# A change to a kernel

A Trainium2 kernel in raw Bass. Each change is traced through the code before it is run; then its result is given, and at the end why.

## The kernel

This version passes the check below. Parts that the changes do not touch are left out, as marked.

~~~python
import concourse.bass as bass
from concourse import mybir
from contextlib import ExitStack
class Steps:
    def __init__(self, sem, names):
        self.sem, self.names = sem, names.split()
    def at(self, round_, name=None):
        n = len(self.names) if name is None else self.names.index(name) + 1
        return round_ * len(self.names) + n
def mixed_layer(nc, x, ctx_in, decay, bonus, gate_w, gate_b, ew1, eb1, ew2, eb2, sw1, sb1, sw2, sb2, out):
    f32, f32r, bf16 = mybir.dt.float32, mybir.dt.float32r, mybir.dt.bfloat16
    i32, u32 = mybir.dt.int32, mybir.dt.uint32
    ALU, ACT, AX = mybir.AluOpType, mybir.ActivationFunctionType, mybir.AxisListType
    P = 128
    B, T, D = x.shape
    E, _, HR = ew1.shape
    S_EXP, _, HS = sw1.shape
    GB = 4
    NQ = B // GB
    TT = 32
    TB = T // TT
    NT = NQ * TB
    QT = GB * T
    NTOK = B * T
    KC = D // P
    CB = D // 32
    HC = CB // 2
    CPS = HS // P
    CH = S_EXP * CPS
    NCH = NQ * CH
    RING = 3
    BR = 96
    TPE = NTOK // P
    SLOT_TILES = 2 * NTOK // P + E
    TROWS = E * TPE + SLOT_TILES
# ... lines 36 to 42 left out
    ew1_c = ew1.rearrange("e (k p) h -> e p k h", p=P)
    xn_dram = nc.dram_tensor("xn_rows", (NTOK, D), f32, kind="Internal").ap()
    table_dram = nc.dram_tensor("slot_table", (TROWS * P, 1), i32, kind="Internal").ap()
    y_dram = nc.dram_tensor("expert_rows", (2 * NTOK + SLOT_TILES * P, D), f32, kind="Internal").ap()
    xn_tiles = xn_dram.rearrange("(n p) d -> n p d", p=P)
    table_rows = table_dram.rearrange("(r p) o -> r (p o)", p=P)
    y_quads = y_dram[0:2 * NTOK].rearrange("(j q tb p) d -> j q p tb d", j=2, q=NQ, p=P)
    top = ExitStack()
    with top:
        def sb(name, shape, dt=f32, where=top):
            return where.enter_context(nc.sbuf_tensor(name, shape, dt))
# ... lines 54 to 61 stand in the diff
        ones16 = sb("ones16", [P, E])
        neg_half = sb("neg_half", [P, TB])
        iota_e = sb("iota_e", [P, E])
        ebase = sb("ebase", [P, E])
        thr = sb("thr", [P, TPE])
        iota_p = sb("iota_p", [P, 1])
        tokid = sb("tokid", [P, NT, 2], i32)
        tok_stage = sb("tok_stage", [P, 2], i32)
# ... lines 70 to 72 left out
        gw_f = sb("gw_f", [P, KC, E])
        gw2 = sb("gw2", [P, KC, P], f32r)
        sel = sb("sel", [64, E])
        gb_b = sb("gb_b", [P, E])
        b1_rows = sb("b1_rows", [CH, P])
        b1_col = sb("b1_col", [P, CH])
        eb1_at = sb("eb1_at", [64, P])
        bias_f = sb("bias_f", [BR, D])
        bias_r = sb("bias_r", [BR, D], f32r)
# ... lines 82 to 107 left out
        c_all = sb("c_all", [P, NT, 2])
# ... lines 109 to 118 left out
        shared_mem = ExitStack()
        w1_raw = sb("w1_raw", [P, RING, KC, P], where=shared_mem)
        w2_raw = sb("w2_raw", [P, RING, D], where=shared_mem)
        w1hi = sb("w1hi", [P, RING, KC, P], f32r, shared_mem)
        w1lo = sb("w1lo", [P, RING, KC, P], f32r, shared_mem)
        w2hi = sb("w2hi", [P, RING, D], f32r, shared_mem)
        w2lo = sb("w2lo", [P, RING, D], f32r, shared_mem)
        hf = sb("hf", [P, RING, QT], where=shared_mem)
        hhi = sb("hhi", [P, RING, QT], f32r, shared_mem)
        hlo = sb("hlo", [P, RING, QT], f32r, shared_mem)
        shared_mem.close()
        routed_mem = ExitStack()
        xg = sb("xg", [P, 4, D], where=routed_mem)
        xghi = sb("xghi", [P, 2, KC, P], f32r, routed_mem)
# ... lines 133 to 140 stand in the diff
        ysb = sb("ysb", [P, 4, D], where=routed_mem)
# ... lines 142 to 150 stand in the diff
        wp = sb("wp", [P, CB, TS], where=wkv_mem)
        kp = sb("kp", [P, CB, TS], where=wkv_mem)
        kn = sb("kn", [P, TB, D], where=wkv_mem)
        vin = sb("vin", [P, TB, D], where=wkv_mem)
        vp = sb("vp", [P, CB, T], where=wkv_mem)
        mx = sb("mx", [P, HC, TS], where=wkv_mem)
        ea = sb("ea", [P, HC, TS], where=wkv_mem)
        eb = sb("eb", [P, HC, TS], where=wkv_mem)
        eu = sb("eu", [P, HC, T], where=wkv_mem)
        en = sb("en", [P, HC, T], where=wkv_mem)
        bv = sb("bv", [P, HC, TS], where=wkv_mem)
# ... lines 162 to 169 stand in the diff
        ohT = sb("ohT", [64, P])
        ids_i = sb("ids_i", [P, P], i32)
        ids_f = sb("ids_f", [P, P])
        code = sb("code", [P, P])
        second = sb("second", [P, P])
        pad = sb("pad", [P, P])
        xrow = sb("xrow", [P, P], i32)
# ... lines 177 to 182 left out
        acc = [top.enter_context(nc.psum_tensor(f"acc{i}", [P, D], f32)) for i in range(TB)]
        up = [top.enter_context(nc.psum_tensor(f"up{i}", [P, QT], f32)) for i in range(RING)]
        misc = top.enter_context(nc.psum_tensor("misc", [P, 512], f32))
        CBT0, RANK0 = 128, 256
        t_bank = [misc, up[0]]
        r_bank = [up[1], up[2]]
        y_bank = [acc[0], acc[1]]
        x_in = [sem(f"x_in{q}") for q in range(NQ)]
# ... lines 191 to 200 stand in the diff
        acc_free = sem("acc_free")
        rstd1, rstd2 = sem("rstd1"), sem("rstd2")
        gexp, xhi_ok, cbt_ok = sem("gexp"), sem("xhi_ok"), sem("cbt_ok")
        xT_ps, gate_ps, lg_ps, rank_ps = sem("xT_ps"), sem("gate_ps"), sem("lg_ps"), sem("rank_ps")
        b1_ps, cnt_ps, rv_ps, ids_ps, bs_ps = sem("b1_ps"), sem("cnt_ps"), sem("rv_ps"), sem("ids_ps"), sem("bs_ps")
        b1_ok = sem("b1_ok")
        ln1 = Steps(sem("ln1"), "s0 s1 s2 s3 a0 a1 a2 a3 veps n0 n1 n2 n3 tk tv")
        wscan = sem("wscan")
        wz = Steps(sem("wz"), "wm z z2")
        wkv = Steps(sem("wkv"), "bmul sp sq aq ap den ev num nt nr y")
# ... lines 211 to 218 left out
        con = Steps(sem("con"), "k0 w0 ea eb bv half bias0 ms ones o16 cb0 cb1 cb2 gz wcol ghi glo bhi1 bhi2 blo bhi3")
        pcon = Steps(sem("pcon"), "id0 tri0 sel0 id tri sela selb ie eb thr ip tok dump stage z")
        cph = Steps(sem("cph"), "cnt cmp nt tend fin es ctiles ts trow0 rve trow oh tri")
        tvec = Steps(sem("tvec"), "rvT ohT idf code bs pad second padrow srow xrow yrow")
        pst, cz = sem("pst"), sem("cz")
        rx, rT, rup, ry = sem("rx"), sem("rT"), sem("rup"), sem("ry")
        r1hi, r2hi, rhh, rff, rxh = sem("r1hi"), sem("r2hi"), sem("rhh"), sem("rff"), sem("rxh")
        r1lo, r2lo, rhl, rxl = sem("r1lo"), sem("r2lo"), sem("rhl"), sem("rxl")
        rye = [sem("rye0"), sem("rye1")]
        idx_ok = sem("idx_ok")
        yst = [sem(f"yst{i}") for i in range(4)]
        comb1, comb2s = sem("comb1"), sem("comb2s")
        block = top.enter_context(nc.Block())
        def need(eng, s, value):
            if not isinstance(value, int) or value > 0:
# ... lines 234 to 240 stand in the diff
                step(c0 + j)
                head(j)
            at = c0 + 2
            if q < NQ - 1:
                if q == 0:
                    for s in range(2):
                        for j in range(9):
                            step(at + 9 * s + j)
                            half(s, j)
                else:
                    with eng.Fori(0, 2) as s:
                        for j in range(9):
                            step(at + 9 * s + j, at + j)
                            half(s, j)
                at += 18
                mid()
            if q == 0:
                for j in range(3):
                    step(at + j)
                    tile(0, j)
            with eng.Fori(1 if q == 0 else 0, TB - 1) as tb:
                for j in range(3):
                    step(at + 3 * tb + j, at + j)
                    tile(tb, j)
            at += 3 * (TB - 1)
            for j in range(3):
                step(at + j)
                tile(TB - 1, j)
            at += 3
            if q == NQ - 1:
                for j in range(3):
# ... lines 272 to 303 stand in the diff
            with eng.Fori(0, rounds) as i:
                for j in range(5, 9):
                    one(4 * i + j, j)
            for s in range(5 + 4 * rounds, SLOT_TILES):
                one(s, s)
            if (SLOT_TILES - 1) % 2 == parity:
                y(SLOT_TILES - 1, SLOT_TILES - 1)
# ... lines 311 to 313 left out
        def _(sp):
            def load_quad(q):
                for g in range(GB):
                    sp.dma_start(X2[32 * g:32 * g + 32, q], xq[q, g]).then_inc(x_in[q], 16)
                need(sp, ln1.sem, ln1.at(q - 1) if q else 0)
                for g in range(GB):
                    sp.dma_start(vin[32 * g:32 * g + 32], vq[q, g]).then_inc(v_in, 16)
            def load_w1(c, static, n):
                need(sp, w1_hi, c - 2)
                need(sp, w1_lo, c - 2)
                sp.dma_start(w1_raw[:, static % RING], sw1_c[n // CPS, n % CPS]).then_inc(w1_in[static % RING], 16)
            def load_w2(c, static, n):
                need(sp, w2_hi, c - 2)
                need(sp, w2_lo, c - 2)
                sp.dma_start(w2_raw[:, static % RING], sw2_c[n // CPS, n % CPS]).then_inc(w2_in[static % RING], 16)
            load_quad(0)
            for k, v in ((u_col, bonus), (w_col, decay)):
                for g in range(GB):
                    sp.dma_start(k[32 * g:32 * g + 32], v.rearrange("(b p) -> p b", p=32)).then_inc(uw_in, 16)
            for c in range(RING):
                load_w1(c, c, c)
            sp.dma_start(gw_f[:], gate_w.rearrange("(k p) e -> p k e", p=P)).then_inc(c_in, 16)
            sp.dma_start(gb_b[:], gate_b.rearrange("(o e) -> o e", o=1).broadcast_to([P, E])).then_inc(c_in, 16)
            sp.dma_start(b1_rows[:], sb1.rearrange("s (n h) -> (s n) h", h=P)).then_inc(c_in, 16)
            sp.dma_start(eb1_at[32:32 + E], eb1).then_inc(c_in, 16)
            sp.wait_ge(con.sem, con.at(0, "bias0"))
            for r in range(3):
                sp.dma_start(bias_f[32 * r:32 * r + E], eb2).then_inc(c_in, 16)
                sp.dma_start(bias_f[32 * r + E:32 * r + E + S_EXP], sb2).then_inc(c_in, 16)
            for q in range(NQ):
                if q < NQ - 1:
                    load_quad(q + 1)
                last = q == NQ - 1
                n3 = 9
                c0 = CH * q
# ... lines 349 to 354 stand in the diff
                with sp.Fori(1, n3) as i:
                    for j in range(3):
                        n = 3 * i + j
# ... lines 358 to 386 stand in the diff
            def splits(o, lhs, rhs, start, stop):
                nc.tensor.matmul(o, lhs[0], rhs[0], start=start, stop=False)
                nc.tensor.matmul(o, lhs[0], rhs[1], start=False, stop=False)
                return nc.tensor.matmul(o, lhs[1], rhs[0], start=False, stop=stop)
            def up_product(c, static, q):
                slot, par = static % RING, q % 2
                need(pe, w1_hi, c + 1)
                need(pe, w1_lo, c + 1)
                need(pe, h_hi, c - 2)
                need(pe, h_full, c - 2)
                for k in range(KC):
                    last = splits(up[slot][:], (w1hi[:, slot, k], w1lo[:, slot, k]),
                                  (xhi[:, par, k], xlo[:, par, k]), k == 0, k == KC - 1)
                last.then_inc(up_done, 1)
# ... lines 401 to 403 left out
            class step:
                engine = pe
                def __new__(cls, c, static=None):
                    static = c if static is None else static
                    q, n = static // CH, static % CH
                    slot = static % RING
                    ahead = static + 2
                    if isinstance(c, int) and ahead % CH == 0 and ahead < NCH:
                        block_ready(ahead // CH)
                    if not isinstance(c, int) or ahead < NCH:
                        up_product(c + 2, ahead, ahead // CH)
                    need(pe, w2_hi, c + 1)
                    need(pe, w2_lo, c + 1)
                    need(pe, h_hi, c + 1)
# ... lines 418 to 424 left out
                    need(pe, h_lo, c + 1)
                    for t in range(TB):
                        last = nc.tensor.matmul(acc[t][:], hlo[:, slot, P * t:P * t + P], w2hi[:, slot],
                                                start=False, stop=False)
                    last.then_inc(down_done, 1)
                    if isinstance(c, int) and n == CH - 1:
                        pe.wait_ge(cbt_ok, TB * (q + 1))
                        for t in range(TB):
                            last = nc.tensor.matmul(acc[t][:], cbT[:, t], bias_r[:], start=False, stop=True)
                        last.then_inc(acc_ready, 1)
            def transpose_x(t, rows, bank):
                pe.wait_ge(norm, t + 1)
                for k in range(KC):
                    last = nc.tensor.transpose(bank[:, P * k:P * k + P], rows[:, P * k:P * k + P], ident[:])
                last.then_inc(xT_ps, 1)
            def gate_product(q):
                pe.wait_ge(con.sem, con.at(0))
                block_ready(q)
                for k in range(KC):
                    nc.tensor.matmul(misc[:], gw2[:, k], xhi[:, q % 2, k], start=k == 0, stop=False)
                    last = nc.tensor.matmul(misc[:], gw2[:, k], xlo[:, q % 2, k], start=False, stop=k == KC - 1)
                last.then_inc(gate_ps, 1)
            def gate_transpose(q):
                pe.wait_ge(gsm.sem, gsm.at(q, "parts"))
                for tb in range(TB):
                    last = nc.tensor.matmul(misc[:, E * tb:E * tb + E], lgT[:, P * tb:P * tb + P], sel[:],
                                            start=True, stop=True)
                last.then_inc(lg_ps, 1)
# ... lines 453 to 460 left out
            nc.tensor.transpose(misc[:, 0:CH], b1_rows[:], ident[0:CH, 0:CH]).then_inc(b1_ps, 1)
# ... lines 462 to 468 left out
            for q in range(NQ):
                def head(j, q=q):
                    if j == 0:
                        gate_transpose(q)
                def tile(tb, j, q=q):
                    t = TB * q + tb
                    if j == 0 and q < NQ - 1:
# ... lines 476 to 479 left out
                    if j == 1:
                        if q < NQ - 1:
# ... lines 482 to 488 left out
                def late(j):
# ... lines 490 to 494 left out
                schedule(q, step, head, lambda s, j: None, lambda: None, tile, late)
                if q < NQ - 1:
# ... lines 497 to 505 left out
            def routed_T(s, static):
                i = static % 2
                pe.wait_ge(g_in[static % 4], 16 * ((s - static) // 4 + static // 4 + 1))
                need(pe, rxh, s - 1)
                need(pe, rxl, s - 1)
                for k in range(KC):
                    last = nc.tensor.transpose(t_bank[i][:, P * k:P * k + P], xg[:, static % 4, P * k:P * k + P],
                                               ident[:])
                last.then_inc(rT, 1)
            def routed_up(s, static):
                i = static % 2
                pe.wait_ge(rxh, s + 1)
                pe.wait_ge(rxl, s + 1)
                pe.wait_ge(r1hi, s + 1)
                pe.wait_ge(r1lo, s + 1)
                need(pe, rhh, s - 1)
                need(pe, rff, s - 1)
                for k in range(KC):
                    last = splits(r_bank[i][:, 0:P], (e1hi[:, i, k], e1lo[:, i, k]), (xghi[:, i, k], xglo[:, i, k]),
                                  k == 0, k == KC - 1)
# ... lines 526 to 537 stand in the diff
            routed_up(0, 0)
            NL = SLOT_TILES // 4 - 1
            for s in range(4):
                routed_T(s + 2, s + 2)
                routed_up(s + 1, s + 1)
                routed_down(s, s)
            with pe.Fori(1, NL) as it:
                for j in range(4):
# ... lines 546 to 549 left out
            for s in range(4 * NL, SLOT_TILES):
                if s + 2 < SLOT_TILES:
                    routed_T(s + 2, s + 2)
                if s + 1 < SLOT_TILES:
# ... lines 554 to 556 left out
        def _(act):
            def split_w1(c, static):
                slot = static % RING
                act.wait_ge(w1_in[slot], 16 * uses(c, static))
                need(act, up_done, c - 2)
                nc.scalar.copy(w1hi[:, slot], w1_raw[:, slot]).then_inc(w1_hi, 1)
            class step:
                engine = act
                def __new__(cls, c, static=None):
                    static = c if static is None else static
                    slot, n = static % RING, static % CH
                    cc = c % CH if isinstance(c, int) else c - CH * (static // CH)
                    bias = b1_col[:, bass.ds(cc, 1)]
                    act.wait_ge(b1_ok, 1)
                    act.wait_ge(up_done, c + 1)
                    need(act, down_done, c - 2)
                    nc.scalar.activation(hhi[:, slot], up[slot][:], ACT.Gelu, bias=bias).then_inc(h_hi, 1)
                    act.wait_ge(b1_ok, 1)
                    need(act, h_lo, c - 2)
                    nc.scalar.activation(hf[:, slot], up[slot][:], ACT.Gelu, bias=bias).then_inc(h_full, 1)
                    act.wait_ge(w2_in[slot], 16 * uses(c, static))
                    nc.scalar.copy(w2hi[:, slot], w2_raw[:, slot]).then_inc(w2_hi, 1)
                    if not isinstance(c, int) or c + 3 < NCH:
# ... lines 580 to 596 left out
                act.wait_ge(wkv.sem, wkv.at(r, "den"))
                nc.scalar.activation(en[:], ea[:, :, 1:], ACT.Ln).then_inc(wexp.sem, 1)
                act.wait_ge(wexp.sem, wexp.at(r, "ln"))
                nc.scalar.activation(en[:], en[:], ACT.Exp, scale=-1.0).then_inc(wexp.sem, 1)
            def gate_exp(q):
                act.wait_ge(gsm.sem, gsm.at(q, "sub"))
                nc.scalar.activation(gates[:], gates[:], ACT.Exp).then_inc(gexp, 1)
            def x_hi(t, par, tb, bank):
# ... lines 605 to 610 stand in the diff
                nc.scalar.copy(cbT[:, tb], misc[0:BR, CBT0:CBT0 + P]).then_inc(cbt_ok, 1)
            nc.scalar.preload_act_table_set("natural_log_exp_and_others")
            for c in range(RING):
                split_w1(c, c)
            act.wait_ge(b1_ps, 1)
            nc.scalar.copy(b1_col[:], misc[:, 0:CH]).then_inc(b1_ok, 1)
            act.wait_ge(b1_ok, 1)
            for s in range(2):
# ... lines 619 to 628 left out
            for q in range(NQ):
                def head(j, q=q):
                    if j == 1:
                        gate_exp(q)
                def half(s, j, q=q):
# ... lines 634 to 643 left out
                            wkv_exp(r, name)
                    if j == 6:
                        nc.scalar.preload_act_table_set("natural_log_exp_and_others")
                        wkv_reciprocal(r)
                def tile(tb, j, q=q):
                    if j == 1 and q < NQ - 1:
                        if q:
                            act.wait_ge(up_done, CH * q)
# ... lines 652 to 660 stand in the diff
            act.wait_ge(w2_lo, NCH)
            act.wait_ge(w2_hi, NCH)
            act.wait_ge(h_full, NCH)
            def routed_w1(s, static):
# ... lines 665 to 674 stand in the diff
                need(act, rup, s - 1)
                nc.scalar.copy(xghi[:, i], t_bank[i][:].rearrange("p (k n) -> p k n", k=KC)).then_inc(rxh, 1)
            def routed_h(s, static):
                i = static % 2
                b = bslot[:, bass.ds(s, 1)]
                act.wait_ge(tvec.sem, tvec.at(0))
                act.wait_ge(rup, s + 1)
                need(act, ry, s - 1)
                nc.scalar.activation(rhi[:, i], r_bank[i][:, 0:P], ACT.Gelu, bias=b).then_inc(rhh, 1)
                act.wait_ge(tvec.sem, tvec.at(0))
                need(act, rhl, s - 1)
                nc.scalar.activation(rf[:, i], r_bank[i][:, 0:P], ACT.Gelu, bias=b).then_inc(rff, 1)
            def routed_y(s, static):
                n = static % 4
                act.wait_ge(ry, s + 1)
# ... lines 690 to 696 stand in the diff
            def f(ap):
                return ap.bitcast(f32)
            def split_w1(c, static):
                slot = static % RING
                dve.wait_ge(w1_hi, c + 1)
                dve.wait_ge(w1_in[slot], 16 * uses(c, static))
                need(dve, up_done, c - 2)
                V.tensor_tensor(w1lo[:, slot], w1_raw[:, slot], f(w1hi[:, slot]), ALU.subtract).then_inc(w1_lo, 1)
            class step:
                engine = dve
                def __new__(cls, c, static=None):
# ... lines 708 to 711 left out
                    need(dve, down_done, c - 2)
                    V.tensor_tensor(hlo[:, slot], hf[:, slot], f(hhi[:, slot]), ALU.subtract).then_inc(h_lo, 1)
                    dve.wait_ge(w2_hi, c + 1)
                    dve.wait_ge(w2_in[slot], 16 * uses(c, static))
                    V.tensor_tensor(w2lo[:, slot], w2_raw[:, slot], f(w2hi[:, slot]), ALU.subtract).then_inc(w2_lo, 1)
                    if not isinstance(c, int) or c + 3 < NCH:
# ... lines 718 to 722 left out
            def ln1_stats(q):
# ... lines 724 to 726 left out
                for tb in range(TB):
                    V.bn_stats(st6[:, tb], X2[:, q, tb]).then_inc(ln1.sem, 1)
# ... lines 729 to 733 left out
            def ln1_apply(q):
                dve.wait_ge(rstd1, q + 1)
                if q:
                    dve.wait_ge(xn_out, 16 * TB * q)
                    dve.wait_ge(xT_ps, TB * q)
                for tb in range(TB):
                    V.tensor_scalar(kn[:, tb], X2[:, q, tb], mv[:, tb, 0:1], rstd[:, tb:tb + 1],
                                    ALU.subtract, ALU.mult).then_inc(ln1.sem, 1)
                after(ln1, q, "n3")
# ... lines 743 to 751 left out
            def wkv_scan(q, s):
                cs, r = bass.ds(HC * s, HC), 2 * q + s
# ... lines 754 to 758 left out
            def wkv_z(q, s):
                cs, r = bass.ds(HC * s, HC), 2 * q + s
# ... lines 761 to 765 left out
                V.tensor_tensor(pp[:, :, 1:], kp[:, cs, 1:], qq[:, :, 1:], ALU.subtract).then_inc(wz.sem, 1)
            def wkv_z2(q, s):
                cs, r = bass.ds(HC * s, HC), 2 * q + s
                dve.wait_ge(ku, r + 1)
                after(wz, r, "z")
                V.tensor_tensor(qq[:, :, 1:], ku_sum[:, cs, :], m_prev, ALU.subtract).then_inc(wz.sem, 1)
            def wkv_part(q, s, part):
                r = 2 * q + s
                cs = bass.ds(HC * s, HC)
# ... lines 775 to 817 left out
            def wkv_back(q, s):
                r = 2 * q + s
                after(wkv, r, "y")
                cols = bass.ds(32 * HC * s, 32 * HC)
# ... lines 822 to 824 left out
                V.tensor_tensor(X2[:, q, :, cols], X2[:, q, :, cols], yT, ALU.add)\
                    .then_inc(x2_ok, 1)
            def ln2_quad(q):
                dve.wait_ge(x2_ok, 2 * (q + 1))
                after(ln1, q, "n3")
                for tb in range(TB):
                    V.bn_stats(st6[:, tb], X2[:, q, tb]).then_inc(ln2.sem, 1)
# ... lines 832 to 836 left out
            def ln2_apply(q, tb, t, rows):
                dve.wait_ge(rstd2, q + 1)
                if q:
                    dve.wait_ge(xn_out, 16 * t)
                    dve.wait_ge(xT_ps, t)
                V.tensor_scalar(rows, X2[:, q, tb], mv[:, tb, 0:1],
                                rstd[:, bass.ds(tb, 1)], ALU.subtract, ALU.mult).then_inc(norm, 1)
            def x_lo(tb, par, t, bank):
                dve.wait_ge(xhi_ok, t + 1)
                tok = bass.ds(P * tb, P)
                V.tensor_tensor(xlo[:, par, :, tok], bank[:].rearrange("p (k n) -> p k n", k=KC),
                                f(xhi[:, par, :, tok]), ALU.subtract).then_inc(xlo_ok, 1)
            def spread(col):
                return col.unsqueeze(2).broadcast_to([P, TB, E])
            def gate_parts(q):
                dve.wait_ge(gate_ps, q + 1)
                V.tensor_copy(lgT[:], misc[0:64]).then_inc(gsm.sem, 1)
            def gates_max(q):
# ... lines 855 to 860 left out
                V.tensor_tensor(gates[:], logits[:], spread(gmax[:]), ALU.subtract).then_inc(gsm.sem, 1)
# ... lines 862 to 870 left out
            def route_pick(q, tb, t):
# ... lines 872 to 883 left out
                rdo(V.tensor_copy(c_all[:, t] if isinstance(t, int) else c_all[:, t, :], top8[:, 0:2]))
# ... lines 885 to 890 left out
            def route_combine(t):
# ... lines 892 to 899 left out
                rdo(V.tensor_tensor(cb96[:, 64:64 + E], comb[:], f(chi[:]), ALU.subtract))
            def route_place(t):
                dve.wait_ge(rank_ps, t + 1)
                dve.wait_ge(cbt_ok, t + 1)
                rdo(V.tensor_tensor(rb[:], misc[:, RANK0:RANK0 + E], ebase[:], ALU.add))
                after(rt, t, "rank")
                for j in range(2):
                    rdo(V.tensor_tensor(rsel[:, j], oh[:, j], rb[:], ALU.mult))
                after(rt, t, "m2")
                rdo(V.tensor_reduce(posf[:], rsel[:], AX.X, ALU.add))
                after(rt, t, "pos")
# ... lines 911 to 916 stand in the diff
                    V.tensor_tensor(X2[:, q, t], X2[:, q, t], acc[t][:], ALU.add).then_inc(acc_free, 1)
            const(V.memset(kp[:, :, 0:1], NEG))
            const(V.memset(wp[:, :, 0:1], NEG))
            const(V.memset(ea[:, :, 0:1], 0.0))
            const(V.memset(eb[:, :, 0:1], 0.0))
            const(V.memset(bv[:, :, 0:1], 0.0))
            const(V.memset(neg_half[:], -0.5))
# ... lines 924 to 957 left out
            const(V.tensor_tensor(gw2[:, :, 32:32 + E], gw_f[:], f(gw2[:, :, 0:E]), ALU.subtract))
# ... lines 959 to 969 left out
            const(V.tensor_tensor(bias_r[32:64], bias_f[32:64], f(bias_r[32:64]), ALU.subtract))
            after(con, 0, None)
            for q in range(NQ):
                def head(j, q=q):
                    if j == 0:
# ... lines 975 to 977 left out
                        if q < NQ - 1:
                            ln1_stats(q + 1)
                    else:
                        gates_max(q)
                        if q < NQ - 1:
# ... lines 983 to 986 left out
                def mid(q=q):
                    gates_norm(q)
                    ln2_quad(q + 1)
                def half(s, j, q=q):
                    wkv_part(q + 1, s, j)
                def tile(tb, j, q=q):
                    t = TB * q + tb
                    if j == 0:
                        if q < NQ - 1:
                            ln2_apply(q + 1, tb, t + TB, xt)
                        route_pick(q, tb, t)
                    if j == 1:
                        route_combine(t)
                        if q < NQ - 1:
                            if q:
                                dve.wait_ge(up_done, CH * q)
# ... lines 1003 to 1005 left out
                def late(j):
# ... lines 1007 to 1010 left out
                def slots():
# ... lines 1012 to 1025 left out
                    cdo(V.tensor_tensor(fin_n[:], fin_e[:], nt[:], ALU.mult))
                    after(cph, 0, "ctiles")
                    cdo(V.tensor_reduce(ts[:], fin_n[:], AX.X, ALU.add))
                    cdo(V.scalar_tensor_tensor(out=trow[:], in0=e_s[:], scalar=float(TPE), in1=iota_p[:],
                                               op0=ALU.mult, op1=ALU.add))
                    cdo(V.tensor_scalar(rv[:, 0:1], e_s[:], float(E - 1), None, ALU.min))
                    after(cph, 0, "rve")
                    cdo(V.tensor_tensor(trow[:], trow[:], ts[:], ALU.subtract))
# ... lines 1034 to 1040 stand in the diff
            V.tensor_copy(ohT[32:32 + E], misc[32:32 + E, 0:P]).then_inc(tvec.sem, 1)
            dve.wait_ge(tab_in, 16)
            V.tensor_copy(ids_f[0:SLOT_TILES], ids_i[0:SLOT_TILES]).then_inc(tvec.sem, 1)
            dve.wait_ge(ids_ps, 1)
            dve.wait_ge(bs_ps, 1)
            V.tensor_scalar(code[:], misc[:, P:2 * P], 1.0, None, ALU.subtract).then_inc(tvec.sem, 1)
            V.tensor_copy(bslot[:], misc[:, 2 * P:3 * P]).then_inc(tvec.sem, 1)
            after(tvec, 0, "code")
            V.tensor_scalar(pad[:], code[:], 0.0, None, ALU.is_lt).then_inc(tvec.sem, 1)
            V.tensor_scalar(second[:], code[:], float(NTOK), float(-NTOK), ALU.is_ge, ALU.mult).then_inc(tvec.sem, 1)
            after(tvec, 0, "second")
            V.tensor_tensor(pad[:], pad[:], dump[:], ALU.mult).then_inc(tvec.sem, 1)
            V.tensor_tensor(second[:], second[:], code[:], ALU.add).then_inc(tvec.sem, 1)
            after(tvec, 0, "srow")
# ... lines 1055 to 1078 stand in the diff
                need(dve, rup, s - 1)
                V.tensor_tensor(xglo[:, i], t_bank[i][:].rearrange("p (k n) -> p k n", k=KC), f(xghi[:, i]),
                                ALU.subtract).then_inc(rxl, 1)
                n = static % 4
                V.tensor_copy(idx[:, n:n + 1], xrow[:, bass.ds(s + 4, 1)]).then_inc(idx_ok, 1)
            def routed_h(s, static):
                i = static % 2
                dve.wait_ge(rhh, s + 1)
                dve.wait_ge(rff, s + 1)
                need(dve, ry, s - 1)
                V.tensor_tensor(rlo[:, i], rf[:, i], f(rhi[:, i]), ALU.subtract).then_inc(rhl, 1)
            def routed_y(s, static):
                n = static % 4
                dve.wait_ge(ry, s + 1)
# ... lines 1093 to 1109 stand in the diff
            G = nc.gpsimd
            def const(ins):
                ins.then_inc(pcon.sem, 1)
            const(G.memset(ident[:], 0.0))
            const(G.memset(tri[:], 1.0))
            const(G.memset(sel[:], 0.0))
            pool.wait_ge(pcon.sem, pcon.at(0, "sel0"))
            const(G.affine_select(out=ident[:], in_=ident[:], compare_op=ALU.not_equal, fill=1.0, base=0,
# ... lines 1118 to 1135 left out
            pool.dma_start(table_dram.rearrange("(p n) o -> p (n o)", p=P), zero_i[:]).then_inc(tz, 16)
# ... lines 1137 to 1142 left out
            def key_plus_bonus(q):
                pool.wait_ge(uw_in, 16 * 2 * GB)
                pool.wait_ge(ln1.sem, ln1.at(q, "tk"))
                for s in range(2):
                    cs = bass.ds(HC * s, HC)
                    G.tensor_tensor(ku_sum[:, cs, :], kp[:, cs, 1:], u_col[:, cs].unsqueeze(2).broadcast_to([P, HC, T]),
                                    ALU.add).then_inc(ku, 1)
            def store_rows(t, rows):
                pool.wait_ge(norm, t + 1)
                pool.dma_start(xn_tiles[t], rows).then_inc(xn_out, 16)
            def scatter(t):
                need(pool, scat, 32 * t)
# ... lines 1155 to 1158 left out
                pool.indirect_dma_start(out=table_dram[:, :], out_offset=bass.IndirectOffsetOnAxis(
                    ap=pos_stage[:, 0:1], axis=0), in_=tok_stage[:, 0:1], in_offset=None).then_inc(scat, 16)
                pool.indirect_dma_start(out=table_dram[:, :], out_offset=bass.IndirectOffsetOnAxis(
                    ap=pos_stage[:, 1:2], axis=0), in_=tok_stage[:, 1:2], in_offset=None).then_inc(scat, 16)
            pool.wait_ge(con.sem, con.at(0, "half"))
# ... lines 1164 to 1168 left out
            pool.wait_ge(tz, 16)
            for q in range(NQ):
                if q < NQ - 1:
# ... lines 1172 to 1174 left out
                else:
                    pool.wait_ge(xT_ps, NT)
                    pool.wait_ge(xn_out, 16 * NT)
                    G.memset(rv[:], 0.0).then_inc(cz, 1)
                    G.memset(ids_f[:], 0.0).then_inc(cz, 1)
                def tile(tb):
                    if q < NQ - 1:
# ... lines 1182 to 1185 left out
                with pool.Fori(1 if q == 0 else 0, TB) as tb:
# ... lines 1187 to 1189 left out
            pool.indirect_dma_start(out=ids_i[0:SLOT_TILES, :], out_offset=None, in_=table_rows[:, :],
                                    in_offset=bass.IndirectOffsetOnAxis(ap=trow_i[0:SLOT_TILES, 0:1], axis=0))\
                .then_inc(tab_in, 16)
            pool.wait_ge(tvec.sem, tvec.at(0))
            pool.wait_ge(xn_out, 16 * NT)
            pool.wait_ge(down_done, NCH)
            pool.wait_ge(h_lo, NCH)
            pool.wait_ge(w2_lo, NCH)
            pool.wait_ge(w1_lo, NCH)
            def gather(s, static):
                n = static % 4
                need(pool, rT, s - 3)
                pool.wait_ge(idx_ok, 1 if isinstance(s, int) and s < 4 else s - 2)
                apart(pool)
                pool.indirect_dma_start(out=xg[:, n], out_offset=None, in_=xn_dram[:, :],
                                        in_offset=bass.IndirectOffsetOnAxis(ap=idx[:, n:n + 1], axis=0))\
                    .then_inc(g_in[n], 16)
            def scatter_y(s, static):
                n = static % 4
                pool.wait_ge(rye[static % 2], y_taken(s, static))
# ... lines 1210 to 1228 stand in the diff
def kernel(**inputs):
    import numpy as np
    import concourse.bacc as bacc
    from concourse import mybir as mb
    from concourse.bass_utils import run_bass_kernel_spmd
    nc = bacc.Bacc("TRN2", target_bir_lowering=False, num_devices=1)
    arrays, args = {}, []
# ... lines 1236 to 1245 left out
~~~

## The check

Each version is built for the chip and then run in the instruction-level simulator with its race detector on. The run must end, and the outputs must be finite and agree with the reference within bounds. A version can fail by a data race, a semaphore race, a deadlock, NaN or inf, wrong values, a read of memory that it has not written, or a refusal by the build. The simulator fills memory that was never written with NaN and refuses most reads of bytes that still belong to an earlier tile.

## Change 1, to the kernel above

~~~diff
--- before.py
+++ after.py
@@ -54,8 +54,15 @@
         def sem(name):
             return top.enter_context(nc.semaphore(name))
         X2 = sb("X2", [P, NQ, TB, D])
-        xhi = sb("xhi", [P, 2, KC, QT], f32r)
-        xlo = sb("xlo", [P, 2, KC, QT], f32r)
+        x_mem = ExitStack()
+        xs = sb("xs", [P, 2, 2, KC, QT], f32r, x_mem)
+        x_mem.close()
+        xhi, xlo = xs[:, :, 0], xs[:, :, 1]
+        raw_mem = ExitStack()
+        e2raw = sb("e2raw", [P, E, D], where=raw_mem)
+        raw_mem.close()
+        e2lo = sb("e2lo", [P, E, D], f32r)
+        EH = E // 2
         ident = sb("ident", [P, P])
         tri = sb("tri", [P, P], bf16)
         ones_bf = sb("ones_bf", [P, P], bf16)
@@ -133,8 +140,6 @@
         xglo = sb("xglo", [P, 2, KC, P], f32r, routed_mem)
         e1hi = sb("e1hi", [P, 2, KC, P], f32r, routed_mem)
         e1lo = sb("e1lo", [P, 2, KC, P], f32r, routed_mem)
-        e2hi = sb("e2hi", [P, 2, D], f32r, routed_mem)
-        e2lo = sb("e2lo", [P, 2, D], f32r, routed_mem)
         rf = sb("rf", [P, 2, P], where=routed_mem)
         rhi = sb("rhi", [P, 2, P], f32r, routed_mem)
         rlo = sb("rlo", [P, 2, P], f32r, routed_mem)
@@ -142,9 +147,6 @@
         idx = sb("idx", [P, 4], i32, routed_mem)
         idy = sb("idy", [P, 4], i32, routed_mem)
         routed_mem.close()
-        combine_mem = ExitStack()
-        yg = sb("yg", [P, 2, 2, TB, D], where=combine_mem)
-        combine_mem.close()
         sb("rings", [P, 13824])
         wkv_mem = ExitStack()
         TS = T + 1
@@ -162,8 +164,11 @@
         pp = sb("pp", [P, HC, TS], where=wkv_mem)
         qq = sb("qq", [P, HC, TS], where=wkv_mem)
         wkv_mem.close()
-        ew1_sb = sb("ew1_sb", [P, E, KC, P])
-        ew2_sb = sb("ew2_sb", [P, E, D])
+        weights_mem = ExitStack()
+        ew1_sb = sb("ew1_sb", [P, E, KC, P], where=weights_mem)
+        e2hi = sb("e2hi", [P, E, D], f32r, weights_mem)
+        weights_mem.close()
+        yg = sb("yg", [P, NQ, 2, TB, D])
         cmp = sb("cmp", [P, E, TPE])
         rv = sb("rv", [P, P])
         rvT = sb("rvT", [1, P], i32)
@@ -191,10 +196,10 @@
         v_in, uw_in, c_in = sem("v_in"), sem("uw_in"), sem("c_in")
         w1_in = [sem(f"w1_in{i}") for i in range(RING)]
         w2_in = [sem(f"w2_in{i}") for i in range(RING)]
-        ew_in, xn_out, tz, y_out, out_done = sem("ew_in"), sem("xn_out"), sem("tz"), sem("y_out"), sem("out_done")
+        ew_in, e2_in, xn_out, tz, y_out, out_done = sem("ew_in"), [sem("e2_in0"), sem("e2_in1")], sem("xn_out"), sem("tz"), sem("y_out"), sem("out_done")
         scat, tab_in = sem("scat"), sem("tab_in")
         g_in = [sem(f"g_in{i}") for i in range(4)]
-        yg_in = [sem(f"yg_in{i}") for i in range(2)]
+        yg_in = [[sem(f"yg_in{q}{j}") for j in range(2)] for q in range(NQ)]
         w1_hi, w2_hi, h_hi, h_full = sem("w1_hi"), sem("w2_hi"), sem("h_hi"), sem("h_full")
         w1_lo, w2_lo, h_lo = sem("w1_lo"), sem("w2_lo"), sem("h_lo")
         up_done, down_done, acc_ready = sem("up_done"), sem("down_done"), sem("acc_ready")
@@ -234,7 +239,7 @@
                 eng.wait_ge(s, value)
         def apart(eng):
             eng.nop(nofuse=True)
-        def schedule(q, step, head, half, mid, tile, late=None):
+        def schedule(q, step, head, half, mid, tile, late=None, rest=None):
             eng = step.engine
             c0 = CH * q
             for j in range(2):
@@ -272,32 +277,31 @@
                     step(at + j)
                     late(j)
                 at += 3
-                rest = (c0 + CH - at) // 3
-                with eng.Fori(0, rest - 1) as i:
+                rounds = (c0 + CH - at) // 3 - 1
+                with eng.Fori(0, rounds) as i:
                     for j in range(3):
                         step(at + 3 * i + j, at + j)
-                at += 3 * (rest - 1)
+                        if rest:
+                            rest(i, j)
+                at += 3 * rounds
                 for j in range(3):
                     step(at + j)
                 at += 3
             assert at == c0 + CH
         def uses(c, static):
             return (c - static) // 3 + static // 3 + 1 if not isinstance(c, int) else c // 3 + 1
-        def routed_rounds(eng, w1, x, w2, h, y, parity):
+        def routed_rounds(eng, w1, x, h, y, parity):
             def one(s, static):
                 last = s if isinstance(s, int) else 0
                 h(s, static)
                 if last + 2 < SLOT_TILES:
                     w1(s + 2, static + 2)
                     x(s + 2, static + 2)
-                if last + 1 < SLOT_TILES:
-                    w2(s + 1, static + 1)
                 if (not isinstance(s, int) or s) and (static - 1) % 2 == parity:
                     y(s - 1, static - 1)
             for s in range(2):
                 w1(s, s)
                 x(s, s)
-            w2(0, 0)
             for s in range(5):
                 one(s, s)
             rounds = (SLOT_TILES - 2 - 5) // 4
@@ -349,6 +353,8 @@
                 if last:
                     sp.wait_ge(xT_ps, NT)
                     sp.wait_ge(xn_out, 16 * NT)
+                    sp.wait_ge(up_done, CH * (NQ - 1))
+                    sp.wait_ge(gate_ps, NQ - 1)
                 for n in range(3):
                     load_w2(c0 + n, c0 + n, n)
                     load_w1(c0 + n + 3, c0 + n + 3, n + 3)
@@ -358,29 +364,25 @@
                         load_w2(c0 + n, c0 + j, n)
                         load_w1(c0 + n + 3, c0 + j, n + 3)
                     if last:
-                        sp.dma_start(ew1_sb[:, i], ew1_c[i]).then_inc(ew_in, 16)
-                        sp.dma_start(ew2_sb[:, i], ew2[i]).then_inc(ew_in, 16)
+                        for e in (2 * i - 2, 2 * i - 1):
+                            sp.dma_start(ew1_sb[:, e], ew1_c[e]).then_inc(ew_in, 16)
+                        sp.dma_start(e2raw[:, i - 1], ew2[i - 1]).then_inc(e2_in[0], 16)
                 for n in range(3 * n3, CH):
                     load_w2(c0 + n, c0 + n, n)
                     if c0 + n + 3 < NCH:
                         load_w1(c0 + n + 3, c0 + n + 3, (n + 3) % CH)
-                if last:
-                    for i in [0, *range(n3, E)]:
-                        sp.dma_start(ew1_sb[:, i], ew1_c[i]).then_inc(ew_in, 16)
-                        sp.dma_start(ew2_sb[:, i], ew2[i]).then_inc(ew_in, 16)
+            sp.wait_ge(up_done, NCH)
+            for e in range(EH, E):
+                sp.dma_start(e2raw[:, e], ew2[e]).then_inc(e2_in[1], 16)
             for n in range(4):
                 sp.wait_ge(yst[n], 16 * (SLOT_TILES // 4))
-            def load_rows(q, par):
+            for q in range(NQ):
                 for j in range(2):
-                    sp.dma_start(yg[:, par, j], y_quads[j, q]).then_inc(yg_in[par], 16)
-            for q in range(2):
-                load_rows(q, q)
+                    sp.dma_start(yg[:, q, j], y_quads[j, q]).then_inc(yg_in[q][j], 16)
             for q in range(NQ):
                 sp.wait_ge(comb2s, TB * (q + 1))
                 for g in range(GB):
                     sp.dma_start(outq[q, g], X2[32 * g:32 * g + 32, q]).then_inc(out_done, 16)
-                if q + 2 < NQ:
-                    load_rows(q + 2, q % 2)
             sp.wait_ge(out_done, 16 * GB * NQ)
         @block.tensor
         def _(pe):
@@ -526,12 +528,13 @@
                 last.then_inc(rup, 1)
             def routed_down(s, static):
                 i = static % 2
-                pe.wait_ge(r2hi, s + 1)
-                pe.wait_ge(r2lo, s + 1)
+                e = pe.value_load(rvT[0:1, bass.ds(s, 1)], min_val=0, max_val=E - 1)
                 pe.wait_ge(rhh, s + 1)
                 pe.wait_ge(rhl, s + 1)
                 need(pe, rye[i], y_taken(s, static) - 1)
-                splits(y_bank[i][:], (rhi[:, i], rlo[:, i]), (e2hi[:, i], e2lo[:, i]), True, True).then_inc(ry, 1)
+                splits(y_bank[i][:], (rhi[:, i], rlo[:, i]), (e2hi[:, e], e2lo[:, e]), True, True).then_inc(ry, 1)
+            pe.wait_ge(r2hi, E)
+            pe.wait_ge(r2lo, E)
             pe.wait_ge(acc_free, TB * NQ)
             routed_T(0, 0)
             routed_T(1, 1)
@@ -605,6 +608,9 @@
                 act.wait_ge(xT_ps, t + 1)
                 nc.scalar.copy(xhi[:, par, :, bass.ds(P * tb, P)],
                                bank[:].rearrange("p (k n) -> p k n", k=KC)).then_inc(xhi_ok, 1)
+            def split_e2(half, e):
+                act.wait_ge(e2_in[half], 16 * EH)
+                nc.scalar.copy(e2hi[:, e], e2raw[:, e]).then_inc(r2hi, 1)
             def combine_T(t, tb, q):
                 act.wait_ge(rank_ps, t + 1)
                 need(act, acc_ready, q)
@@ -652,9 +658,14 @@
                         x_hi(TB * (q + 1) + tb, (q + 1) % 2, tb, misc)
                     if j == 2:
                         combine_T(TB * q + tb, tb, q)
-                schedule(q, step, head, half, lambda: None, tile, lambda j: None)
+                def rest(i, j):
+                    if j < 2:
+                        split_e2(0, 2 * i + j)
+                schedule(q, step, head, half, lambda: None, tile, lambda j: None, rest)
+            with act.Fori(EH, E) as e:
+                split_e2(1, e)
             act.wait_ge(tvec.sem, tvec.at(0))
-            act.wait_ge(ew_in, 32 * E)
+            act.wait_ge(ew_in, 16 * E)
             act.wait_ge(down_done, NCH)
             act.wait_ge(h_lo, NCH)
             act.wait_ge(w1_lo, NCH)
@@ -665,10 +676,6 @@
                 e = act.value_load(rvT[0:1, bass.ds(s, 1)], min_val=0, max_val=E - 1)
                 need(act, rup, s - 1)
                 nc.scalar.copy(e1hi[:, static % 2], ew1_sb[:, e]).then_inc(r1hi, 1)
-            def routed_w2(s, static):
-                e = act.value_load(rvT[0:1, bass.ds(s, 1)], min_val=0, max_val=E - 1)
-                need(act, ry, s - 1)
-                nc.scalar.copy(e2hi[:, static % 2], ew2_sb[:, e]).then_inc(r2hi, 1)
             def routed_x(s, static):
                 i = static % 2
                 act.wait_ge(rT, s + 1)
@@ -690,7 +697,7 @@
                 need(act, yst[n], 16 * ((s - static) // 4 + static // 4))
                 nc.scalar.copy(idy[:, n:n + 1], yrow[:, bass.ds(s, 1)])
                 nc.scalar.copy(ysb[:, n], y_bank[1][:]).then_inc(rye[1], 1)
-            routed_rounds(act, routed_w1, routed_x, routed_w2, routed_h, routed_y, 1)
+            routed_rounds(act, routed_w1, routed_x, routed_h, routed_y, 1)
         @block.vector
         def _(dve):
             V = nc.vector
@@ -911,6 +918,9 @@
                 need(dve, scat, 32 * t)
                 rdo(V.tensor_copy(pos_stage[:], posf[:]))
                 rdo(V.tensor_tensor(msum[:], msum[:], member[:], ALU.add))
+            def split_e2(e):
+                dve.wait_ge(r2hi, e + 1)
+                V.tensor_tensor(e2lo[:, e], e2raw[:, e], f(e2hi[:, e]), ALU.subtract).then_inc(r2lo, 1)
             def take_block(q):
                 dve.wait_ge(acc_ready, q + 1)
                 for t in range(TB):
@@ -1034,7 +1044,10 @@
                     cdo(V.tensor_scalar(rv[:, 32:32 + E], iota_e[:], rv[:, 0:1], None, ALU.is_equal))
                     after(cph, 0, "trow")
                     cdo(V.tensor_copy(trow_i[:], trow[:]))
-                schedule(q, step, head, half, mid, tile, late)
+                def rest(i, j):
+                    if j < 2:
+                        split_e2(2 * i + j)
+                schedule(q, step, head, half, mid, tile, late, rest)
             take_block(NQ - 1)
             dve.wait_ge(rv_ps, 1)
             V.tensor_copy(rvT[:], misc[0:1, 0:P]).then_inc(tvec.sem, 1)
@@ -1055,24 +1068,20 @@
             V.tensor_scalar(xrow[:], second[:], 0.0, None, ALU.max).then_inc(tvec.sem, 1)
             V.tensor_tensor(yrow[:], pad[:], code[:], ALU.add).then_inc(tvec.sem, 1)
             after(tvec, 0, None)
-            dve.wait_ge(ew_in, 32 * E)
+            dve.wait_ge(ew_in, 16 * E)
             dve.wait_ge(down_done, NCH)
             dve.wait_ge(w1_lo, NCH)
             dve.wait_ge(w2_lo, NCH)
             dve.wait_ge(h_lo, NCH)
             V.tensor_copy(idx[:], xrow[:, 0:4]).then_inc(idx_ok, 1)
+            with dve.Fori(EH, E) as e:
+                split_e2(e)
             def routed_w1(s, static):
                 i = static % 2
                 e = dve.value_load(rvT[0:1, bass.ds(s, 1)], min_val=0, max_val=E - 1)
                 dve.wait_ge(r1hi, s + 1)
                 need(dve, rup, s - 1)
                 V.tensor_tensor(e1lo[:, i], ew1_sb[:, e], f(e1hi[:, i]), ALU.subtract).then_inc(r1lo, 1)
-            def routed_w2(s, static):
-                i = static % 2
-                e = dve.value_load(rvT[0:1, bass.ds(s, 1)], min_val=0, max_val=E - 1)
-                dve.wait_ge(r2hi, s + 1)
-                need(dve, ry, s - 1)
-                V.tensor_tensor(e2lo[:, i], ew2_sb[:, e], f(e2hi[:, i]), ALU.subtract).then_inc(r2lo, 1)
             def routed_x(s, static):
                 i = static % 2
                 dve.wait_ge(rxh, s + 1)
@@ -1093,17 +1102,18 @@
                 need(dve, yst[n], 16 * ((s - static) // 4 + static // 4))
                 V.tensor_copy(idy[:, n:n + 1], yrow[:, bass.ds(s, 1)])
                 V.tensor_copy(ysb[:, n], y_bank[0][:]).then_inc(rye[0], 1)
-            routed_rounds(dve, routed_w1, routed_x, routed_w2, routed_h, routed_y, 0)
+            routed_rounds(dve, routed_w1, routed_x, routed_h, routed_y, 0)
             for q in range(NQ):
-                dve.wait_ge(yg_in[q % 2], 32 * (q // 2 + 1))
+                dve.wait_ge(yg_in[q][0], 16)
                 for tb in range(TB):
                     t = TB * q + tb
-                    V.scalar_tensor_tensor(out=X2[:, q, tb], in0=yg[:, q % 2, 0, tb], scalar=c_all[:, t, 0:1],
+                    V.scalar_tensor_tensor(out=X2[:, q, tb], in0=yg[:, q, 0, tb], scalar=c_all[:, t, 0:1],
                                            in1=X2[:, q, tb], op0=ALU.mult, op1=ALU.add).then_inc(comb1, 1)
+                dve.wait_ge(yg_in[q][1], 16)
                 for tb in range(TB):
                     t = TB * q + tb
                     dve.wait_ge(comb1, t + 1)
-                    V.scalar_tensor_tensor(out=X2[:, q, tb], in0=yg[:, q % 2, 1, tb], scalar=c_all[:, t, 1:2],
+                    V.scalar_tensor_tensor(out=X2[:, q, tb], in0=yg[:, q, 1, tb], scalar=c_all[:, t, 1:2],
                                            in1=X2[:, q, tb], op0=ALU.mult, op1=ALU.add).then_inc(comb2s, 1)
         @block.gpsimd
         def _(pool):
@@ -1210,19 +1220,19 @@
                 apart(pool)
                 pool.indirect_dma_start(out=y_dram[:, :], out_offset=bass.IndirectOffsetOnAxis(
                     ap=idy[:, n:n + 1], axis=0), in_=ysb[:, n], in_offset=None).then_inc(yst[n], 16)
-            for s in range(4):
+            for s in range(6):
                 gather(s, s)
             for s in range(4):
-                gather(s + 4, s + 4)
+                gather(s + 6, s + 6)
                 scatter_y(s, s)
-            rounds = (SLOT_TILES - 8) // 4
+            rounds = (SLOT_TILES - 4 - 6) // 4
             with pool.Fori(0, rounds) as i:
                 for j in range(4, 8):
-                    gather(4 * i + j + 4, j + 4)
+                    gather(4 * i + j + 6, j + 6)
                     scatter_y(4 * i + j, j)
             for s in range(4 + 4 * rounds, SLOT_TILES):
-                if s + 4 < SLOT_TILES:
-                    gather(s + 4, s + 4)
+                if s + 6 < SLOT_TILES:
+                    gather(s + 6, s + 6)
                 scatter_y(s, s)
 _INS = ["x", "ctx_2048", "L0_xattn_w", "L0_xattn_u", "L0_ffn_gate_w", "L0_ffn_gate_b", "L0_ffn_ew1", "L0_ffn_eb1",
         "L0_ffn_ew2", "L0_ffn_eb2", "L0_ffn_sw1", "L0_ffn_sb1", "L0_ffn_sw2", "L0_ffn_sb2"]
~~~

### Trace

1. Hunks in order.
 - `xs` replaces `xhi`/`xlo`; `x_mem` and `raw_mem` close at once; `e2raw` and permanent `e2lo` [P,E,D] follow; `EH = E // 2`.
 - Routed `e2hi`/`e2lo` rings and `combine_mem` go. `weights_mem` holds `ew1_sb` and a full `e2hi`, and `yg` [P,NQ,2,TB,D] follows.
 - New semaphores: `e2_in[0..1]`, `yg_in[q][j]`.
 - `schedule` gains `rest(i, j)` in the last quarter's loop; `routed_rounds` loses `w2`.
 - SP: two added waits, `ew1_sb` loaded two per trip, `e2raw` halves on `e2_in`, all `yg` loads up front.
 - PE: `routed_down` indexes `e2hi[:, e]`, with waits `r2hi`, `r2lo` >= E.
 - ACT and DVE: `split_e2` in `rest` for one half and in a `Fori(EH, E)` for the other; `routed_w2` goes; `ew_in` falls to `16 * E`.
 - DVE combine waits per `j`. Pool: gathers run six ahead instead of four.

2. Sizes. The constant 13824 in `sb("rings", ...)` equals the shared set: w1 three times 1536, w2 three times 1536, h three times 1536, so D = 512, KC = 4, QT = 512, T = 128, TB = 4. The schedule's `assert at == c0 + CH` gives 2 + 18 + 12 = 32 = CH. SP's `e in (2 * i - 2, 2 * i - 1)` for i = 1..8 covers 0..15, and `e2raw[:, i - 1]` covers 0..7, so E = 16 and EH = 8. B is not printed; take c0 = 32(NQ-1) symbolically.

3. Does the build run out of space? `xs` is 2*2*4*512*4 = 32768 bytes and `e2raw` is 16*512*4 = 32768. Both stacks close before `e2lo` (32768) is allocated, so all three share one place, as `rings` does for its sets. The permanent block is the size of the old `xhi` plus `xlo`. `yg` with NQ = 4 is 65536 bytes, what the old two weight tensors took. There is no evident growth in that case.

4. Does `e2raw` destroy live x data? Its first 8 experts cover 16384 bytes, parity 0 of `xs`. The last quarter, if NQ is even, uses parity 1. SP waits `up_done >= CH * (NQ - 1)` and `gate_ps >= NQ - 1`, which cover the parity-0 readers. The second half waits `up_done >= NCH`. `e2lo[:, e]` is written over the `e2raw[:, e]` it reads, element on element with the same size; ACT's read is ordered by `r2hi >= e + 1`. These accesses are ordered.

5. Can the SP waits at the head of the last quarter stall? `up_done = c0` means up product c0-1, which PE issues at step c0-3. Its w1 was loaded in the preceding quarter, and that step's w2 too. SP's next loads are for c0 and beyond, so nothing waited on depends on them.

6. Where does the new ACT wait sit? In the last quarter: head uses 2 steps, tiles 9 + 3, late 3, so `at = c0 + 17`. `rounds = 15 // 3 - 1 = 4`, and `rest` gives `2 * i + j` = 0..7, which covers EH. At i = 0, j = 0 ACT runs `step(c0 + 17)` and then `split_e2(0, 0)`, which begins `act.wait_ge(e2_in[half], 16 * EH)`: 128, all eight first-half loads, before the first split.

7. Can SP issue all eight by then? Each of SP's trips i = 1..8 first issues three `load_w2`/`load_w1` pairs with n = 3i..3i+2, then one `e2raw` load. `load_w2(c)` has `need(sp, w2_hi, c - 2)`. ACT's step c increments `w2_hi` once, through `nc.scalar.copy(w2hi...)`, so after step c0+17 the count is c0 + 18.
 - i = 1: n = 3..5, asks at most `w2_hi >= c0 + 3`; `e2_in[0]` can reach 16.
 - i = 6: n = 18..20, asks at most c0 + 18; met. `e2_in[0]` can reach 96.
 - i = 7: n = 21, `load_w2(c0 + 21)` asks `w2_hi >= c0 + 19`. That increment belongs to ACT's step c0+18, after the wait of step 6.

8. Is there another route to 128? `e2_in[0]` is incremented only by `e2raw[:, i - 1]` in that loop; the loads after it use `e2_in[1]`. Loads i = 7 and i = 8 stand behind `load_w2(c0 + 21)` in SP's single program. SP is one sequencer, and a semaphore wait is performed there before dispatch, as the Trainium skill's DMA page says in stating that DMA engines do not wait on semaphores. The later `e2raw` commands are therefore never issued.

9. Could ACT run ahead of its wait, or could someone else raise `w2_hi`? ScalarE is strict FIFO by the Trainium skill's TensorE page, and the waiting program has one order; the copy for c0+18 is later in it. ACT lines 580 to 596 are left out, but PE's and DVE's `w2_hi >= c + 1` at step c agree with one increment per step. The cycle is closed: ACT needs 128 from SP, which stands at 96; SP needs c0 + 19 from ACT, which stands at c0 + 18.

10. DVE and PE. DVE's `rest(0, 0)` waits `r2hi >= 1`, which never comes. PE goes on until `h_hi >= c0 + 19` and stops. No engine breaks the cycle.

11. Gathers six ahead. Gather s waits `rT >= s - 3` and `idx_ok >= s - 2`; the latter is reached by DVE's x(s-4). Gather s+6 now stands before scatter s, and needs T(s+2) and x(s+2). DVE reaches x(s+2) after at most y(s-2), which needs scatter s-6, already earlier on Pool. That order has no cycle. Slots `xg[:, n]` and `idx[:, n]` are reused only after T(s-4), which waited on `g_in`.

12. Trip counts on Pool: 0..5, 6..9, then 10..4r+9, then from 4r+10; continuous, with a bound of SLOT_TILES - 1 from `rounds`.

13. Combine. Each `yg_in[q][j]` has one DMA and a wait of 16. `yg` overlays `ew1_sb` and `e2hi`; its loads come after all `yst`, which follow the last routed products.

14. Weighing. The only fault found is the cycle of steps 6 to 9, and it holds on every schedule, because it rests on counts and program order. It is met in the last quarter, before any routed work. The forecast is a hang: ACT at `e2_in[0] >= 128`, SP at `w2_hi >= c0 + 19`.

Verdict before the run: it deadlocks (chance of passing: 4 in 100).

### Result

The version deadlocked.

~~~text
DeadlockException: Deadlock detected!
simulate(): machine quiescent with 5 timeline(s) still parked — deadlock:
  Core 0: SP waits for ACT, ACT waits for SP.
  The program has branches, so an instruction said to be still to come may never run.
  Core 0: SP is stuck at I-634 (EventSemaphore, just before kernel.py:332): w2_hi (Sem135) is 114 and must be >= 115. ACT I-6141 (TensorCopy, kernel.py:581) adds 1 on each pass of its loop, and ACT is stuck in that loop at I-10406; 5 more instructions would add to it.
  Core 0: ACT is stuck at I-10406 (FusedRegOps, just before kernel.py:613): e2_in0 (Sem114) is 96 and must be >= 128. SP I-783 (DMACopy, kernel.py:369) adds 16 on each pass of its loop, and SP is stuck in that loop at I-634.
  Core 0: DVE is stuck at I-10517 (FusedRegOps, just before kernel.py:923): r2hi (Sem185) is 0 and must be >= 1. ACT I-6150 (TensorCopy, kernel.py:613) would add 1, but comes 1 instruction after I-10406, where ACT is stuck; 2 more instructions would add to it.
  Core 0: PL is stuck at I-10047 (EventSemaphore, just after kernel.py:1200): tvec (Sem177) is 0 and must be >= 11. DVE I-9285 (TensorCopy, kernel.py:1053) would add 1, but comes 42 instructions after I-10517, where DVE is stuck; 10 more instructions would add to it.
  Core 0: PE is stuck at I-3731 (EventSemaphore, just before kernel.py:425): w2_hi (Sem135) is 114 and must be >= 115. ACT I-6141 (TensorCopy, kernel.py:581) adds 1 on each pass of its loop, and ACT is stuck in that loop at I-10406; 5 more instructions would add to it.
~~~

## Trying a fix

Steps 6 to 9 found this fault. ACT's e2_in0 stands at 96 of 128 and SP's w2_hi at 114 of 115, so c0 = 96. All eight first-half e2raw loads must be issued before SP needs w2_hi >= 115; issuing them ahead of SP's loop does so.

~~~diff
--- before.py
+++ after.py
@@ -359,4 +359,7 @@
                     load_w2(c0 + n, c0 + n, n)
                     load_w1(c0 + n + 3, c0 + n + 3, n + 3)
+                if last:
+                    for e in range(EH):
+                        sp.dma_start(e2raw[:, e], ew2[e]).then_inc(e2_in[0], 16)
                 with sp.Fori(1, n3) as i:
                     for j in range(3):
@@ -367,5 +370,4 @@
                         for e in (2 * i - 2, 2 * i - 1):
                             sp.dma_start(ew1_sb[:, e], ew1_c[e]).then_inc(ew_in, 16)
-                        sp.dma_start(e2raw[:, i - 1], ew2[i - 1]).then_inc(e2_in[0], 16)
                 for n in range(3 * n3, CH):
                     load_w2(c0 + n, c0 + n, n)
~~~

The eight loads still give 128 and now follow only load_w2(c0 + 2), which asks w2_hi >= c0, so ACT's wait cannot block them. They stay behind the added waits on up_done and gate_ps, which cover the parity-0 readers of xs. No allocation changes. The remaining risk is a fault in code that has not yet run: the in-place split, the second half, the six-ahead gathers or the new yg loads. Their counts and orders agree as printed. Chance of passing: 80 in 100.

The patched version passed the check.

The run confirms that with the eight loads ahead of the loop the version passes; it was not run on a chip. The patch cures the fault but gives up the pacing of one `e2raw` load per trip. The forecast's "follow only load_w2(c0 + 2)" is false: `load_w1(c0 + n + 3, c0 + n + 3, n + 3)` also stands ahead and at n = 2 asks `w1_hi` and `w1_lo` >= c0 + 3. No hunk was tested alone.

## Why change 1 failed

The rule is in the code: with counted waits and program order on two engines, a batch that the consumer waits for whole must be issuable from the progress made before that wait. In the kernel before the change half of the expert weight loads stood in this SP loop too, but ACT waited for them (`ew_in, 32 * E`) only after the whole schedule. A chip would hang likewise (not run).

The trace in hindsight. Steps 6 and 7 decided it.

Step 1 is false in "two added waits": SP gains three, with `sp.wait_ge(up_done, NCH)`. Step 10 is false in "PE goes on until `h_hi >= c0 + 19`": PE stops at `need(pe, w2_hi, c + 1)`, which stands before that `h_hi` wait.

Step 9 rested partly on ACT's left-out lines; the count in the message, 18 above a multiple of CH = 32, fits one increment per step. Step 3's open NQ is settled: c0 = 96 gives NQ = 4. Of step 4, six first-half loads were issued in the failing run, but no split ran, and steps 11 to 13 were not reached there. The patched version ran through all of them and passed.

To carry over. When loads are spread over a loop whose other loads wait for a consumer's progress, and that consumer gains a wait for the whole batch midway, compute how many loads the producer can issue by the consumer's step at that wait.
